# A change to a kernel

A Trainium2 kernel in raw Bass. Each change is traced through the code before it is run; then its result is given, and at the end why.

## The inputs

The reference program's inputs, by name, type and shape:

~~~text
L0_attn_query: float32 [1, 4096, 256]
L0_attn_Wq: float32 [256, 256]
L0_attn_bq: float32 [256]
L0_attn_Wk: float32 [256, 256]
L0_attn_bk: float32 [256]
L0_attn_Wv: float32 [256, 256]
L0_attn_bv: float32 [256]
L0_attn_Wo: float32 [256, 256]
L0_attn_bo: float32 [256]
L0_attn_gq: float32 [256]
L0_attn_betaq: float32 [256]
L0_attn_gk: float32 [256]
L0_attn_betak: float32 [256]
L0_attn_gv: float32 [256]
L0_attn_betav: float32 [256]
L0_attn_go: float32 [256]
L0_attn_betao: float32 [256]
L0_attn_scale: float32 []
L0_ffn_scale: float32 [256]
L0_ffn_centroids: float32 [8, 256]
L0_ffn_up_w: float32 [8, 256, 1024]
L0_ffn_down_w: float32 [8, 512, 256]
~~~

## The kernel

This version passes the check below. Parts that the changes do not touch are left out, as marked.

~~~python
from contextlib import ExitStack
import concourse.bass as bass
from concourse import mybir
ALU = mybir.AluOpType
ACT = mybir.ActivationFunctionType
AX = mybir.AxisListType
F32 = mybir.dt.float32
F32R = mybir.dt.float32r
BF16 = mybir.dt.bfloat16
I32 = mybir.dt.int32
U16 = mybir.dt.uint16
P = 128
N = 4096
D = 256
DC = D // P
NT = N // P
E = 8
HID = 512
HC = HID // P
ST = NT + E - 1
PAD = 16
CH = 4
CT = CH * P
NCH = NT // CH
YW = 3 * D + E
ROWA = 2 * D + 1
LN_EPS = 1e-5
RMS_EPS = 1e-6
G_, B_, BETA_, FS_, SCALE_ = 0, 8, 16, 24, 26
NV = 27
C_NEAR, C_TRI, C_PICK, C_SCAN, C_HEAD, C_SUM, C_END = 0, 384, 640, 896, 1024, 1152, 1280
def build(nc, x, wq, wk, wv, wo, vectors, centroids, up_w, down_w, consts, blocks, eye, out):
    with ExitStack() as ctx:
        sem = lambda name: ctx.enter_context(nc.semaphore(name))
        block_arena = [(nc.sbuf_base + 63) // 64 * 64]
        def place(name, shape, dt, at=None):
            size = 4 if dt in (F32, F32R, I32) else 2
            for n in shape[1:]:
                size *= n
            size = (size + 31) // 32 * 32
            if at is None:
                at = block_arena[0]
                block_arena[0] += size
            return nc.alloc_sbuf_tensor_at(name, shape, dt, offset=at), at
        up_raw, at_up = place("up_raw", [P, E, DC, 2 * HID], F32)
        up_lo, _ = place("up_lo", [P, E, DC, 2 * HID], F32R, at=at_up)
        down_sb, at_down = place("down_sb", [P, E, HC, D], F32)
        xs, _ = place("xs", [P, NT, D], F32, at=at_up)
# ... lines 49 to 55 left out
        up_hi, at_hi = place("up_hi", [P, E, DC, 2 * HID], F32R)
# ... lines 57 to 64 left out
        a_sp = [place(f"a_sp{k}", [P, DC, CT], F32R, at=at_w + 4096 * k)[0] for k in range(2)]
# ... lines 66 to 122 left out
        from_id = [place(f"from_id{k}", [P, 1], I32)[0] for k in range(4)]
# ... lines 124 to 131 left out
        neg16, _ = place("neg16", [P, 2], BF16)
        thr2, _ = place("thr2", [P, 2], F32)
        row_a = [place(f"row_a{k}", [P, ROWA], F32, at=at_xn[2 * k] if k < 2 else None)[0] for k in range(4)]
        row_s = [place(f"row_s{k}", [P, D], BF16)[0] for k in range(4)]
        over = [at_w]
        def over_weights(name, n, shape, dt=F32):
            made = []
            for k in range(n):
                made.append(place(f"{name}{k}", shape, dt, at=over[0])[0])
                over[0] += 4 * shape[1] * (shape[2] if len(shape) > 2 else 1)
            return made
        e_xh, e_xl = over_weights("e_xh", 2, [P, DC, P], F32R), over_weights("e_xl", 2, [P, DC, P], F32R)
        e_ht = over_weights("e_ht", 2, [P, HC, P])
        e_gate, e_act = over_weights("e_gate", 2, [P, HID]), over_weights("e_act", 2, [P, HID])
        e_g, e_z, e_o = over_weights("e_g", 2, [P, D]), over_weights("e_z", 2, [P, D]), over_weights("e_o", 4, [P, D])
        assert over[0] <= at_w_end, (over[0], at_w_end)
        assert block_arena[0] <= nc.sbuf_usable_end, (block_arena[0], nc.sbuf_usable_end)
        bank = [ctx.enter_context(nc.psum_tensor(f"bank{k}", [P, 512], F32)) for k in range(8)]
        rows_a = nc.dram_tensor("rows_a", (N, ROWA), F32, kind="Internal").ap()
        rows_s = nc.dram_tensor("rows_s", (N, D), BF16, kind="Internal").ap()
        slots = nc.dram_tensor("slots", (ST * P, 1), I32, kind="Internal").ap()
        near = cst[:, C_NEAR:C_TRI]
        tri = cst[:, C_TRI:C_PICK].rearrange("p (a b) -> p a b", a=2)
        pick = cst[:, C_PICK:C_SCAN]
        scan_tri = cst[:, C_SCAN:C_HEAD]
        head = cst[:, C_HEAD:C_SUM]
        sum_rows = cst[:, C_SUM:C_END]
        ld_w, ld_c, ld_b, x_loaded = sem("ld_w"), sem("ld_c"), sem("ld_b"), sem("x_loaded")
        x_copied, up_loaded, down_loaded = sem("x_copied"), sem("up_loaded"), sem("down_loaded")
        consts_set = sem("consts_set")
        vec_turned, w_turned, vec_kept, bias_mean = sem("vec_turned"), sem("w_turned"), sem("vec_kept"), sem("bias_mean")
        diag_made, rows_made, w_centred, w_high = sem("diag_made"), sem("rows_made"), sem("w_centred"), sem("w_high")
        setup_done, none_made, tables_made = sem("setup_done"), sem("none_made"), sem("tables_made")
        dve_n, pool_n = sem("dve_n"), sem("pool_n")
        group_n, aggr_done, norm_n, sq_done, out_n, neg_made, rows_clear = sem("group_n"), sem("aggr_done"), sem("norm_n"), sem("sq_done"), sem("out_n"), sem("neg_made"), sem("rows_clear")
        stats_done, rstd_done, xn_done, rms_put = sem("stats_done"), sem("rstd_done"), sem("xn_done"), sem("rms_put")
        xt_done, hi_done, lo_done = sem("xt_done"), sem("hi_done"), sem("lo_done")
        row_put = [sem(f"row_put{k}") for k in range(4)]
        qk_done, v_done, squared, rs_done = sem("qk_done"), sem("v_done"), sem("squared"), sem("rs_done")
        spiked, dots_done, var_n, st_n = sem("spiked"), sem("dots_done"), sem("var_n"), sem("st_n")
        sums_done, qt_done, qt_kept = sem("sums_done"), sem("qt_done"), sem("qt_kept")
        hot_done, ranks_done, pos_done, none_put, id_put, ids_back = (
            sem("hot_done"), sem("ranks_done"), sem("pos_done"), sem("none_put"), sem("id_put"), sem("ids_back"))
        m_done, cvec_done, sv_done = sem("m_done"), sem("cvec_done"), sem("sv_done")
        at_done, at_spiked, wo_done, wo_sq, wo_rs, s_made = (sem("at_done"), sem("at_spiked"), sem("wo_done"),
                                                            sem("wo_sq"), sem("wo_rs"), sem("s_made"))
        s_put = [sem(f"s_put{k}") for k in range(2)]
        got = [sem(f"got{k}") for k in range(4)]
        sent = [sem(f"sent{k}") for k in range(4)]
        ext_done, ext_kept, up_done, gate_done, act_done = (sem("ext_done"), sem("ext_kept"), sem("up_done"),
                                                          sem("gate_done"), sem("act_done"))
        up_high, up_split, last_split, ext_high = sem("up_high"), sem("up_split"), sem("last_split"), sem("ext_high")
        eht_done, eht_kept, down_done, z_done, g_done, sg_done, o_done = (
            sem("eht_done"), sem("eht_kept"), sem("down_done"), sem("z_done"), sem("g_done"), sem("sg_done"), sem("o_done"))
        def after(eng, s, count):
            if not isinstance(count, int) or count > 0:
                eng.wait_ge(s, count)
        def tile_of(buffer, t):
            return buffer[:, bass.ds(t, 1), :].rearrange("p a n -> p (a n)")
        def chain(eng, s):
            count = [0]
            def step(ins):
                count[0] += 1
                ins.then_inc(s, 1)
                eng.wait_ge(s, count[0])
            return step
        block = ctx.enter_context(nc.Block())
        @block.sync
        def _(sp):
# ... lines 201 to 207 left out
            sp.dma_start(blk_tab[:, :].bitcast(U16), blocks).then_inc(ld_b, 16)
            sp.dma_start(rows_a[:, D + 1:2 * D + 1], x).then_inc(x_copied, 16)
            sp.wait_ge(none_made, 1)
            sp.dma_start(slots.rearrange("(s p) a -> s (p a)", p=P), none[:, :]).then_inc(none_put, 16)
            sp.wait_ge(setup_done, 1)
            for e in range(0, E, 2):
                sp.dma_start(down_sb[:, e:e + 2, :, :],
                             down_w[e:e + 2].rearrange("e (c p) n -> p e c n", p=P)).then_inc(down_loaded, 16)
            for t in range(NT):
                sp.wait_ge(rms_put, t + 1)
                sp.dma_start(rows_a[t * P:(t + 1) * P, 0:D + 1], xn[t % 4][:, 0:D + 1]).then_inc(row_put[t % 4], 16)
            sp.wait_ge(xn_done, NT)
            sp.wait_ge(stats_done, NT)
            sp.wait_ge(sums_done, NT)
            sp.wait_ge(qt_done, NT)
            for e in range(E):
                sp.dma_start(up_raw[:, e, :, :], up_w[e].rearrange("(c p) n -> p c n", p=P)).then_inc(up_loaded, 16)
            for c in range(NCH):
                if c == NCH // 2:
                    sp.wait_ge(id_put, 16 * NT)
                    sp.dma_start(slot_id[:, :], slots.rearrange("(s p) a -> p (s a)", p=P),
                                 allow_slow_non_contiguous=True).then_inc(ids_back, 16)
                sp.wait_ge(s_made, CH * (c + 1))
                sp.dma_start(rows_s[c * CT:(c + 1) * CT, :].rearrange("(t p) n -> p t n", p=P),
                             s_out[c % 2][:, :, :]).then_inc(s_put[c % 2], 16)
        @block.tensor
        def _(pe):
# ... lines 235 to 267 left out
            def transpose_x(k, i):
                t, s = k + 4 * i, k % 2
                pe.wait_ge(xn_done, t + 1)
                for c in range(DC):
                    last = pe.transpose(bank[s][:, c * P:(c + 1) * P], xn[k % 4][:, c * P:(c + 1) * P], ident[:, :])
                last.then_inc(xt_done, 1)
            def project(k, i):
# ... lines 275 to 277 left out
                for b, c0, c1, done in ((2 + s, 0, 2 * D, qk_done), (4 + s, 2 * D, YW, v_done)):
# ... lines 279 to 292 left out
                    pe.matmul(bank[b][:, 0:cb - c0], b_pick[0:96, :], b_row[0:96, c0:cb],
                              start=False, stop=True).then_inc(done, 1)
            def accumulate(k, i):
                t = k + 4 * i
# ... lines 297 to 306 left out
                pe.matmul(bank[6][:, D:2 * D], pick[:, bass.ds(4 * t, P)], tile_of(v_sp, t + PAD),
                          start=False, stop=False, skip_group_check=True).then_inc(sums_done, 1)
            def step_a(k, i):
                if k < NT:
                    transpose_x(k, i)
                if 0 <= k - 1 < NT:
                    project(k - 1, i)
                if 0 <= k - 3 < NT:
                    accumulate(k - 3, i)
# ... lines 316 to 333 left out
            def attend(k, i):
                c = k + 2 * i
                pe.wait_ge(blk_ready, 16)
                for h in range(DC):
# ... lines 338 to 347 left out
                    for b in range(CH):
                        for n, d in enumerate((2, 4, 8, 16)):
                            for side in range(2):
                                at = PAD + b + (d if side else -d)
                                last = pe.matmul(ps[:, b * P:(b + 1) * P], tile_of(v_sp, CH * c + at)[:, hs],
                                                 tri[:, side, :], start=False,
                                                 stop=(b == CH - 1 and n == 3 and side == 1))
                    last.then_inc(at_done, 1)
            def project_out(k, i):
                c, s = k + 2 * i, k % 2
                pe.wait_ge(at_spiked, DC * (c + 1))
                for pair in range(2):
                    ps = bank[2 + 2 * s + pair]
                    after(pe, s_made, CH * (c - 2) + 2 * pair + 2)
                    for n in range(2):
                        tl = 2 * pair + n
                        o = ps[:, n * D:(n + 1) * D]
                        for m, w in enumerate((wo_hi, wo_lo)):
                            for h in range(DC):
                                pe.matmul(o, a_sp[s][:, h, tl * P:(tl + 1) * P], w[:, h, :],
                                          start=(m == 0 and h == 0), stop=False)
                        last = pe.matmul(o, b_pick[0:96, :], b_row[0:96, 3 * D:4 * D], start=False, stop=True)
                    last.then_inc(wo_done, 1)
            blk_ready = ld_b
            attend(0, 0)
# ... lines 373 to 376 left out
            for k in range(1, 4):
                attend(k, 0)
                project_out(k - 1, 0)
            with pe.Fori(0, NCH // 2 - 2) as i:
                for k in range(4, 6):
                    attend(k, i)
                    project_out(k - 1, i)
            project_out(NCH - 1, 0)
            def turn_rows(k, i):
                s = k + 4 * i
                pe.wait_ge(got[k % 4], 32 * (k // 4 + i + 1))
                after(pe, ext_kept, s)
                for c in range(DC):
                    last = pe.transpose(bank[4][:, c * P:(c + 1) * P], row_a[k % 4][:, c * P:(c + 1) * P], ident[:, :])
                last.then_inc(ext_done, 1)
            def turn_hidden(k, i):
                s = k + 4 * i
                pe.wait_ge(act_done, s + 1)
                after(pe, eht_kept, s)
                for c in range(HC):
                    last = pe.transpose(bank[5][:, c * P:(c + 1) * P], e_act[k % 2][:, c * P:(c + 1) * P], ident[:, :])
                last.then_inc(eht_done, 1)
            def expert_up(k, i):
                s = k + 4 * i
                e = pe.value_load(expert[0:1, bass.ds(s, 1)], min_val=0, max_val=E - 1)
                pe.wait_ge(ext_kept, s + 1)
                after(pe, act_done, s)
                hi, lo = (w[:, bass.ds(e, 1), :, :].rearrange("p a c n -> p (a c) n") for w in (up_hi, up_lo))
                for half in (1, 0):
                    for n, (left, w) in enumerate(((e_xh, hi), (e_xh, lo), (e_xl, hi))):
                        for c in range(DC):
                            last = pe.matmul(bank[2 + half][:, :], left[k % 2][:, c, :],
                                             w[:, c, half * HID:(half + 1) * HID],
                                             start=(n == 0 and c == 0), stop=(n == 2 and c == DC - 1))
                    last.then_inc(up_done, 1)
            def expert_down(k, i):
                s = k + 4 * i
                e = pe.value_load(expert[0:1, bass.ds(s, 1)], min_val=0, max_val=E - 1)
                pe.wait_ge(eht_kept, s + 1)
                after(pe, z_done, s - 1)
                w = down_sb[:, bass.ds(e, 1), :, :].rearrange("p a c n -> p (a c) n")
                for c in range(HC):
                    last = pe.matmul(bank[k % 2][:, 0:D], e_ht[k % 2][:, c, :], w[:, c, :],
                                     start=(c == 0), stop=(c == HC - 1))
                last.then_inc(down_done, 1)
            def step_c(k, i):
                if k < ST:
                    turn_rows(k, i)
                if 0 <= k - 2 < ST:
                    expert_down(k - 2, i)
                if 0 <= k - 1 < ST:
                    turn_hidden(k - 1, i)
                if k < ST:
                    expert_up(k, i)
            pe.wait_ge(pos_done, 2)
            pe.wait_ge(s_made, NT)
            pe.wait_ge(up_split, E - 1)
            pe.wait_ge(last_split, 1)
            pe.wait_ge(down_loaded, 16 * E // 2)
            for k in range(4):
                step_c(k, 0)
            with pe.Fori(0, (ST - 4) // 4) as i:
                for k in range(4, 8):
                    step_c(k, i)
            for k in range(ST // 4 * 4, ST + 2):
                step_c(k, 0)
        @block.scalar
        def _(act):
# ... lines 445 to 448 left out
            act.wait_ge(w_centred, 1)
            act.activation(w_hi[:, :, :], w_cen[:, :, 0:YW], ACT.Copy).then_inc(w_high, 1)
            act.activation(wo_hi[:, :, :], w_cen[:, :, YW:YW + D], ACT.Copy).then_inc(w_high, 1)
            def normalize(k, i):
                t = k + 4 * i
                act.wait_ge(rstd_done, k // 2 + 2 * i + 1)
                act.wait_ge(x_loaded, 16 * (k // 4 + i + 1))
                if k >= 4:
                    act.wait_ge(xt_done, t - 3)
                    act.wait_ge(row_put[k % 4], 16 * (k // 4 + i))
                act.activation(xn[k % 4][:, 0:D], tile_of(xs, t), ACT.Identity, bias=nmr[:, bass.ds(t, 1)],
                               scale=inv_std[:, bass.ds(t, 1), 0:1].rearrange("p a b -> p (a b)")).then_inc(xn_done, 1)
            def step_a(k, i):
                t, s = k + 4 * i, k % 2
                if k < NT:
                    act.wait_ge(xt_done, t + 1)
                    act.activation(x_hi[s][:, :, :], bank[s][:, 0:D].rearrange("p (c n) -> p c n", c=DC),
                                   ACT.Copy).then_inc(hi_done, 1)
                    for c in range(DC):
                        last = act.activation(sq[s][:, c, :], bank[s][:, c * P:(c + 1) * P], ACT.Square,
# ... lines 469 to 488 left out
            for k in range(NT - 4, NT + 1):
                step_a(k, 0)
            def squares_out(k, i):
                c, s = k + 2 * i, k % 2
                for pair in range(2):
                    act.wait_ge(wo_done, 2 * c + pair + 1)
                    for n in range(2):
                        m = 2 * pair + n
                        after(act, wo_sq, CH * (c - 1) + m + 1)
                        act.activation(junk[m][:, :], bank[2 + 2 * s + pair][:, n * D:(n + 1) * D], ACT.Square,
                                       accum_out=ss_out(c, m)).then_inc(wo_sq, 1)
            def ss_out(c, n):
                return ss[:, bass.ds(c * CH + n, 1), 3:4].rearrange("p a b -> p (a b)")
            def high_part(e):
                act.wait_ge(up_loaded, 16 * E)
                act.activation(up_hi[:, e, :, :], up_raw[:, e, :, :], ACT.Copy).then_inc(up_high, 1)
            for k in range(3):
                squares_out(k, 0)
            act.wait_ge(pos_done, 2)
            act.wait_ge(none_put, 16)
            high_part(0)
            act.wait_ge(at_done, DC * (NCH // 2))
            high_part(1)
            with act.Fori(0, NCH // 2 - 2) as i:
                for k in range(3, 5):
                    squares_out(k, i)
            squares_out(NCH - 1, 0)
            act.wait_ge(at_done, DC * NCH)
            for e in (E - 1, *range(2, E - 1)):
                high_part(e)
            def step_c(k, i):
                s, b = k + 4 * i, k % 2
                if k < ST:
                    act.wait_ge(ext_done, s + 1)
                    after(act, up_done, 2 * (s - 1))
                    for c in range(DC):
                        last = act.activation(e_xh[b][:, c, :], bank[4][:, c * P:(c + 1) * P], ACT.Copy,
                                              scale=vc[:, FS_ + c:FS_ + c + 1])
                    last.then_inc(ext_high, 1)
                if k >= 2:
                    act.wait_ge(z_done, s - 1)
                    after(act, sg_done, s - 3)
                    act.activation(e_g[b][:, :], e_z[b][:, :], ACT.Silu).then_inc(g_done, 1)
                if k < ST:
                    act.wait_ge(up_done, 2 * s + 1)
                    after(act, act_done, s - 1)
                    act.activation(e_gate[b][:, :], bank[3][:, :], ACT.Silu,
                                   scale=row_a[k % 4][:, D:D + 1]).then_inc(gate_done, 1)
            for k in range(4):
                step_c(k, 0)
# ... lines 539 to 544 left out
        def _(dve):
            V = nc.vector
# ... lines 547 to 552 left out
            last.then_inc(consts_set, 1)
            def stats(k, i, part=None):
                t = k + 4 * i
                m, v, into = mv2[:, k % 2, 0:1], mv2[:, k % 2, 1:2], tile_of(var_in, t)
# ... lines 557 to 563 left out
                if part in (None, 2):
                    dve.wait_ge(aggr_done, t + 1)
                    V.tensor_scalar(into[:, 0:1], v, LN_EPS, None, ALU.add).then_inc(var_n, 1)
                    V.tensor_scalar(neg_mean[:, bass.ds(t, 1)], m, -1.0, None, ALU.mult)
                if part in (None, 3):
                    dve.wait_ge(var_n, 2 * t + 1)
                    V.reciprocal(inv_var[:, bass.ds(t, 1)], into[:, 0:1]).then_inc(var_n, 1)
                if part in (None, 4):
                    dve.wait_ge(var_n, 2 * t + 2)
# ... lines 573 to 648 left out
            def low_part(k, i):
                t, s = k + 4 * i, k % 2
                dve.wait_ge(hi_done, t + 1)
                dve.wait_ge(sq_done, t + 1)
                V.tensor_tensor(x_lo[s][:, :, :], bank[s][:, 0:D].rearrange("p (c n) -> p c n", c=DC),
                                x_hi[s][:, :, :].bitcast(F32), ALU.subtract).then_inc(lo_done, 1)
            def spikes(k, i, n):
                t, s = k + 4 * i, k % 2
                r = tile_of(rs, t)
                source = bank[2 + s][:, n * D:(n + 1) * D] if n < 2 else bank[4 + s][:, 0:D]
                V.scalar_tensor_tensor(tile_of((q_sp, k_sp, v_sp)[n], t + (PAD if n == 2 else 0)), source,
                                       r[:, n:n + 1], thr[:, n * D:(n + 1) * D], ALU.mult, ALU.is_ge).then_inc(spiked, 1)
            def keep_dots(k, i):
                V.tensor_copy(tile_of(dots, k + 4 * i), bank[4 + k % 2][:, D:D + E + 1]).then_inc(dots_done, 1)
            def keep_qt(k, i):
                t = k + 4 * i
                dve.wait_ge(qt_done, t + 1)
                V.tensor_copy(q_t[:, :, bass.ds(t * P, P)],
                              bank[7][:, 0:P].bitcast(BF16).rearrange("p (c n) -> p c n", c=DC)).then_inc(qt_kept, 1)
# ... lines 668 to 700 left out
            step(V.tensor_copy(m_hi[:, :], m_f[:, :]))
            V.tensor_tensor(m_lo[:, :], m_f[:, :], m_hi[:, :], ALU.subtract).then_inc(m_done, 1)
            scale = vc[:, SCALE_:SCALE_ + 1]
            dve.wait_ge(cvec_done, 1)
# ... lines 705 to 708 left out
            A, B, HOT = ra[:, :, :], rb[:, :, :], hot[:, :, :]
# ... lines 710 to 715 left out
            step(V.scalar_tensor_tensor(A, A, -2.0, over_t(ny[:, :]), ALU.mult, ALU.add))
            step(V.tensor_tensor(A, A, over_e(rt[:, 0, :]), ALU.add))
            step(V.tensor_reduce(rt[:, 1, :], A, AX.X, ALU.min))
            step(V.tensor_tensor(B, A, over_e(rt[:, 1, :]), ALU.is_equal))
            step(V.scalar_tensor_tensor(B, B, -float(E), over_t(eidx[:, :]), ALU.mult, ALU.add))
            step(V.tensor_reduce(rt[:, 1, :], B, AX.X, ALU.min))
            step(V.tensor_scalar(rt[:, 1, :], rt[:, 1, :], float(E), None, ALU.add))
            step(V.tensor_tensor(HOT, over_t(eidx[:, :]), over_e(rt[:, 1, :]), ALU.is_equal))
            V.tensor_copy(hot16[:, :, :], HOT).then_inc(hot_done, 1)
            dve.wait_ge(ranks_done, 1)
            step(V.tensor_copy(A, bank[6][:, NT * E:2 * NT * E].rearrange("p (t e) -> p t e", e=E)))
            for e in range(E):
                last = V.tensor_tensor_scan(rb[:, :, e], ones32[:, 0:NT], ra[:, :, e], 0.0, ALU.mult, ALU.add)
            step(last)
            step(V.tensor_tensor(A, B, A, ALU.subtract))
            step(V.tensor_copy(r8[:, 0, :], rb[:, NT - 1, :]))
            step(V.tensor_tensor(A, bank[6][:, 0:NT * E].rearrange("p (t e) -> p t e", e=E), A, ALU.add))
            by_e = rb[:, :, :].rearrange("p t e -> p (t e)").rearrange("p (e t) -> p e t", e=E)
            step(V.tensor_tensor(by_e, r8[:, 0, :].unsqueeze(2).broadcast_to([P, E, NT]),
                                 lev[:, :].unsqueeze(1).broadcast_to([P, E, NT]), ALU.is_gt))
            step(V.tensor_reduce(r8[:, 1, :], by_e, AX.X, ALU.add))
            step(V.tensor_tensor_scan(r8[:, 2, :], ones32[:, 0:E], r8[:, 1, :], 0.0, ALU.mult, ALU.add))
            step(V.tensor_tensor(r8[:, 3, :], r8[:, 2, :], r8[:, 1, :], ALU.subtract))
            step(V.tensor_scalar(r8[:, 3, :], r8[:, 3, :], float(P), None, ALU.mult))
            step(V.tensor_tensor(A, A, over_t(r8[:, 3, :]), ALU.add))
            step(V.tensor_tensor(A, A, HOT, ALU.mult))
            step(V.tensor_reduce(rt[:, 2, :], A, AX.X, ALU.add))
            V.tensor_copy(pos[:, :], rt[:, 2, :]).then_inc(pos_done, 1)
            step(V.tensor_tensor(tcmp[:, :, :], r8[0:1, 2, :].unsqueeze(1).broadcast_to([1, ST, E]),
                                 tile_no[0:1, :].unsqueeze(2).broadcast_to([1, ST, E]), ALU.is_le))
            step(V.tensor_reduce(tex[:, :], tcmp[:, :, :], AX.X, ALU.add))
            V.tensor_scalar(expert[:, :], tex[:, :], float(E - 1), None, ALU.min).then_inc(pos_done, 1)
            def attention_spikes(k, i):
                c, s = k + 2 * i, k % 2
                after(dve, wo_done, 2 * (c - 1))
                for h in range(DC):
                    dve.wait_ge(at_done, DC * c + h + 1)
                    V.tensor_scalar(a_sp[s][:, h, :], bank[h][:, :], scale, thr2[:, h:h + 1], ALU.mult,
                                    ALU.is_ge).then_inc(at_spiked, 1)
            def output_spikes(k, i):
                c, s = k + 2 * i, k % 2
                if k >= 2:
                    dve.wait_ge(s_put[s], 16 * (k // 2 + i))
                for pair in range(2):
                    dve.wait_ge(wo_rs, 2 * c + pair + 1)
                    for n in range(2):
                        tl = 2 * pair + n
                        V.scalar_tensor_tensor(s_out[s][:, tl, :], bank[2 + 2 * s + pair][:, n * D:(n + 1) * D],
                                               tile_of(rs, c * CH + tl)[:, 3:4], thr[:, 3 * D:4 * D],
                                               ALU.mult, ALU.is_ge).then_inc(s_made, 1)
            def low_part_up(e, marks):
                dve.wait_ge(up_high, marks)
                V.tensor_tensor(up_lo[:, e, :, :], up_raw[:, e, :, :], up_hi[:, e, :, :].bitcast(F32),
                                ALU.subtract).then_inc(up_split, 1)
            for k in range(4):
                attention_spikes(k, 0)
                if k >= 1:
                    output_spikes(k - 1, 0)
            for e in range(2):
                low_part_up(e, e + 1)
            with dve.Fori(0, NCH // 2 - 2) as i:
                for k in range(4, 6):
                    attention_spikes(k, i)
                    output_spikes(k - 1, i)
            output_spikes(NCH - 1, 0)
            for e in range(2, E - 1):
                low_part_up(e, e + 2)
            def step_c(k, i):
                s, b = k + 4 * i, k % 2
                if k < ST:
                    dve.wait_ge(ext_high, s + 1)
                    after(dve, up_done, 2 * (s - 1))
                    for c in range(DC):
                        last = V.scalar_tensor_tensor(e_xl[b][:, c, :], bank[4][:, c * P:(c + 1) * P],
                                                      vc[:, FS_ + c:FS_ + c + 1], e_xh[b][:, c, :].bitcast(F32),
                                                      ALU.mult, ALU.subtract)
                    last.then_inc(ext_kept, 1)
                if 0 <= k - 2 < ST:
                    dve.wait_ge(down_done, s - 1)
                    after(dve, g_done, s - 3)
                    V.tensor_tensor(e_z[b][:, :], bank[b][:, 0:D], row_a[(k - 2) % 4][:, 0:D], ALU.add).then_inc(z_done, 1)
                if 0 <= k - 1 < ST:
                    dve.wait_ge(eht_done, s)
                    after(dve, down_done, s - 2)
                    V.tensor_copy(e_ht[1 - b][:, :, :], bank[5][:, :].rearrange("p (c n) -> p c n", c=HC)).then_inc(eht_kept, 1)
                if 0 <= k - 2 < ST:
                    dve.wait_ge(g_done, s - 1)
                    if k - 2 >= 4:
                        dve.wait_ge(sent[(k - 2) % 4], 16 * ((k - 2) // 4 + i))
                    o = e_o[(k - 2) % 4]
                    V.tensor_tensor(o[:, :], e_g[b][:, :], row_s[(k - 2) % 4][:, :], ALU.mult).then_inc(sg_done, 1)
                    dve.wait_ge(sg_done, s - 1)
                    V.tensor_tensor(o[:, :], o[:, :], row_a[(k - 2) % 4][:, D + 1:2 * D + 1], ALU.add).then_inc(o_done, 1)
                if k < ST:
                    dve.wait_ge(gate_done, s + 1)
                    dve.wait_ge(up_done, 2 * s + 2)
                    after(dve, eht_done, s - 1)
                    V.scalar_tensor_tensor(e_act[b][:, :], bank[2][:, :], row_a[k % 4][:, D:D + 1], e_gate[b][:, :],
                                           ALU.mult, ALU.mult).then_inc(act_done, 1)
            for k in range(4):
                step_c(k, 0)
            with dve.Fori(0, (ST - 4) // 4) as i:
                for k in range(4, 8):
                    step_c(k, i)
# ... lines 820 to 822 left out
        def _(pool):
            G = nc.gpsimd
            step = chain(pool, pool_n)
            def held(s, count):
                after(pool, s, count)
                pool.sem_inc(pool_passed, 1)
# ... lines 829 to 834 left out
            G.iota(tile_no[:, :], [[1, ST]], base=0, channel_multiplier=0, allow_small_or_imprecise_dtypes=True).then_inc(tables_made, 1)
            pool.wait_ge(ld_c, 16 * 4)
            G.tensor_scalar(neg16[:, :], sum_rows[:, 0:2], -16.0, None, ALU.mult).then_inc(neg_made, 1)
            def inverse_stds(pair):
                held(stats_done, 2 * (pair + 1))
                two = bass.ds(2 * pair, 2)
                G.tensor_tensor(inv_std[:, two, :], var_in[:, two, :], half_neg[:, :, :], ALU.pow).then_inc(group_n, 1)
                held(group_n, pair + 1)
                G.tensor_tensor(nmr[:, two], inv_std[:, two, 0:1].rearrange("p a b -> p (a b)"), neg_mean[:, two],
                                ALU.mult).then_inc(rstd_done, 1)
            def put_rms(k, i):
                t = k + 4 * i
                held(xn_done, t + 1)
                G.tensor_copy(xn[k % 4][:, D:D + 1],
                              inv_std[:, bass.ds(t, 1), 1:2].rearrange("p a b -> p (a b)")).then_inc(rms_put, 1)
            def norms(k, i):
                t, s = k + 4 * i, k % 2
                held(squared, 3 * (t + 1))
                held(rs_done, t - 1)
                G.tensor_tensor(pv[:, s, 0:3], tile_of(ss, t)[:, 0:3], eps3[:, :], ALU.add).then_inc(norm_n, 1)
                held(norm_n, t + 1)
                G.tensor_tensor(tile_of(rs, t)[:, 0:3], pv[:, s, 0:3], half_neg[:, :, :].rearrange("p a b -> p (a b)")[:, 0:3], ALU.pow).then_inc(rs_done, 1)
            def step_a(k, i, ahead):
                if k >= 1:
                    norms(k - 1, i)
                if k < NT:
                    put_rms(k, i)
                if ahead and k % 2 == 1:
                    inverse_stds(k // 2 + 2 * i + 3)
# ... lines 864 to 870 left out
            for k in range(NT - 8, NT + 1):
                step_a(k, 0, k < NT - 6)
            def number(c0, c1):
                for t in range(c0, c1):
                    G.indirect_dma_start(slots, bass.IndirectOffsetOnAxis(ap=pos[:, t:t + 1], axis=0),
                                         ids[:, t:t + 1], None, bounds_check=ST * P - 1,
                                         oob_is_err=False).then_inc(id_put, 16)
            def norms_out(k, i):
                c = k + 2 * i
                for pair in range(2):
                    of = lambda buffer: buffer[:, bass.ds(c * CH + 2 * pair, 2), 3:4].rearrange("p a b -> p (a b)")
                    held(wo_sq, CH * c + 2 * pair + 2)
                    held(wo_rs, 2 * c + pair - 1)
                    G.tensor_tensor(pv[:, pair, 0:2], of(ss), eps3[:, 0:2], ALU.add).then_inc(out_n, 1)
                    held(out_n, 2 * c + pair + 1)
                    G.tensor_tensor(of(rs), pv[:, pair, 0:2], half_neg[:, 0, :], ALU.pow).then_inc(wo_rs, 1)
            for k in range(4):
                pool.wait_ge(row_put[k], 16 * NT // 4)
            pool.wait_ge(xt_done, NT)
            for k in range(4):
                G.memset(row_a[k][:, :], 0.0)
                last = G.memset(row_s[k][:, :], 0.0)
            last.then_inc(rows_clear, 1)
            pool.wait_ge(pos_done, 1)
            pool.wait_ge(none_put, 16)
            number(0, NT // 2)
            norms_out(0, 0)
            number(NT // 2, NT)
            with pool.Fori(0, (NCH - 2) // 2) as i:
                for k in range(1, 3):
                    norms_out(k, i)
            norms_out(NCH - 1, 0)
            pool.wait_ge(up_high, 3)
            G.tensor_tensor(up_lo[:, E - 1, :, :], up_raw[:, E - 1, :, :], up_hi[:, E - 1, :, :].bitcast(F32),
                            ALU.subtract).then_inc(last_split, 1)
            def gather(k, i):
                s = k + 4 * i
                held(o_done, s - 3)
                G.tensor_copy(from_id[k % 4][:, :], slot_id[:, bass.ds(s, 1)]).then_inc(from_n, 1)
                held(from_n, s + 1)
                for rows, table in ((row_a, rows_a), (row_s, rows_s)):
                    G.indirect_dma_start(rows[k % 4][:, :], None, table,
                                         bass.IndirectOffsetOnAxis(ap=from_id[k % 4][:, :], axis=0),
                                         bounds_check=N - 1, oob_is_err=False).then_inc(got[k % 4], 16)
            def scatter(k, i):
                s = k + 4 * i
                if k >= 4:
                    held(sent[k % 4], 16 * (k // 4 + i))
                G.tensor_copy(to_id[k % 4][:, :], slot_id[:, bass.ds(s, 1)]).then_inc(to_n, 1)
                held(to_n, s + 1)
                held(o_done, s + 1)
                G.indirect_dma_start(out, bass.IndirectOffsetOnAxis(ap=to_id[k % 4][:, :], axis=0),
                                     e_o[k % 4][:, :], None, bounds_check=N - 1,
                                     oob_is_err=False).then_inc(sent[k % 4], 16)
            pool.wait_ge(ids_back, 16)
            pool.wait_ge(x_copied, 16)
            pool.wait_ge(rows_clear, 1)
            for k in range(2):
                pool.wait_ge(s_put[k], 16 * NCH // 2)
            for k in range(4):
                gather(k, 0)
            for k in range(4, 8):
                scatter(k - 4, 0)
                gather(k, 0)
            with pool.Fori(0, (ST - 11) // 4) as i:
                for k in range(8, 12):
                    scatter(k - 4, i)
                    gather(k, i)
            for k in range(36, ST):
                scatter(k - 4, 0)
                gather(k, 0)
            for k in range(ST - 4, ST):
                scatter(k, 0)
            for k in range(4):
                pool.wait_ge(sent[k], 16 * ((ST - k + 3) // 4))
_NAMES = {"x": "L0_attn_query", "wq": "L0_attn_Wq", "wk": "L0_attn_Wk", "wv": "L0_attn_Wv", "wo": "L0_attn_Wo",
          "centroids": "L0_ffn_centroids", "up_w": "L0_ffn_up_w", "down_w": "L0_ffn_down_w"}
_VECTORS = ["L0_attn_gq", "L0_attn_gk", "L0_attn_gv", "L0_attn_go", "L0_attn_bq", "L0_attn_bk", "L0_attn_bv",
# ... lines 949 to 951 left out
    def bias(dist):
        n = dist + 1
        level = 12 - np.floor(np.log2(n)).astype(np.int64)
        return np.where(n >= N - 1, 0, level)
# ... lines 956 to 986 left out
    return bits(consts), bits(blocks.transpose(1, 0, 2, 3).reshape(P, N)), np.eye(P, dtype=np.float32)
def kernel(**inputs):
# ... lines 989 to 995 left out
    rows = [_np.asarray(inputs[n]).reshape(DC, P) for n in _VECTORS]
# ... lines 997 to 1000 left out
    args = [nc.dram_tensor(f"in_{k}", arrays[k].shape, _mybir.dt.from_np(arrays[k].dtype), kind="ExternalInput").ap()
            for k in order]
    out = nc.dram_tensor("out_x", (N, D), F32, kind="ExternalOutput").ap()
# ... lines 1004 to 1007 left out
~~~

## The check

Each version is built for the chip and then run in the instruction-level simulator with its race detector on. The run must end, and the outputs must be finite and agree with the reference within bounds. A version can fail by a data race, a semaphore race, a deadlock, NaN or inf, wrong values, a read of memory that it has not written, or a refusal by the build. The simulator fills memory that was never written with NaN and refuses most reads of bytes that still belong to an earlier tile.

## Change 1, to the kernel above

~~~diff
--- before.py
+++ after.py
@@ -29,6 +29,10 @@
 G_, B_, BETA_, FS_, SCALE_ = 0, 8, 16, 24, 26
 NV = 27
 C_NEAR, C_TRI, C_PICK, C_SCAN, C_HEAD, C_SUM, C_END = 0, 384, 640, 896, 1024, 1152, 1280
+SPLITS = {4: [(0, 0), (0, 1), (1, 0)], 5: [(1, 1), (5, 0), (6, 0)], 6: [(7, 0), (2, 0)], 7: [(2, 1), (3, 0)],
+          8: [(7, 1), (3, 1), (6, 1), (4, 0), (4, 1), (5, 1)]}
+SPLIT_ORDER = [unit for c in sorted(SPLITS) for unit in SPLITS[c]]
+BY_POOL = [(7, 1), (6, 1)]
 def build(nc, x, wq, wk, wv, wo, vectors, centroids, up_w, down_w, consts, blocks, eye, out):
     with ExitStack() as ctx:
         sem = lambda name: ctx.enter_context(nc.semaphore(name))
@@ -142,8 +146,9 @@
             return made
         e_xh, e_xl = over_weights("e_xh", 2, [P, DC, P], F32R), over_weights("e_xl", 2, [P, DC, P], F32R)
         e_ht = over_weights("e_ht", 2, [P, HC, P])
+        e_o = over_weights("e_o", 4, [P, D])
         e_gate, e_act = over_weights("e_gate", 2, [P, HID]), over_weights("e_act", 2, [P, HID])
-        e_g, e_z, e_o = over_weights("e_g", 2, [P, D]), over_weights("e_z", 2, [P, D]), over_weights("e_o", 4, [P, D])
+        e_g, e_z = over_weights("e_g", 2, [P, D]), over_weights("e_z", 2, [P, D])
         assert over[0] <= at_w_end, (over[0], at_w_end)
         assert block_arena[0] <= nc.sbuf_usable_end, (block_arena[0], nc.sbuf_usable_end)
         bank = [ctx.enter_context(nc.psum_tensor(f"bank{k}", [P, 512], F32)) for k in range(8)]
@@ -176,11 +181,11 @@
         at_done, at_spiked, wo_done, wo_sq, wo_rs, s_made = (sem("at_done"), sem("at_spiked"), sem("wo_done"),
                                                             sem("wo_sq"), sem("wo_rs"), sem("s_made"))
         s_put = [sem(f"s_put{k}") for k in range(2)]
-        got = [sem(f"got{k}") for k in range(4)]
+        got_a, got_s = ([sem(f"{name}{k}") for k in range(4)] for name in ("got_a", "got_s"))
         sent = [sem(f"sent{k}") for k in range(4)]
         ext_done, ext_kept, up_done, gate_done, act_done = (sem("ext_done"), sem("ext_kept"), sem("up_done"),
                                                           sem("gate_done"), sem("act_done"))
-        up_high, up_split, last_split, ext_high = sem("up_high"), sem("up_split"), sem("last_split"), sem("ext_high")
+        up_high, up_split, pool_split, ext_high = sem("up_high"), sem("up_split"), sem("pool_split"), sem("ext_high")
         eht_done, eht_kept, down_done, z_done, g_done, sg_done, o_done = (
             sem("eht_done"), sem("eht_kept"), sem("down_done"), sem("z_done"), sem("g_done"), sem("sg_done"), sem("o_done"))
         def after(eng, s, count):
@@ -384,7 +389,7 @@
             project_out(NCH - 1, 0)
             def turn_rows(k, i):
                 s = k + 4 * i
-                pe.wait_ge(got[k % 4], 32 * (k // 4 + i + 1))
+                pe.wait_ge(got_a[k % 4], 16 * (k // 4 + i + 1))
                 after(pe, ext_kept, s)
                 for c in range(DC):
                     last = pe.transpose(bank[4][:, c * P:(c + 1) * P], row_a[k % 4][:, c * P:(c + 1) * P], ident[:, :])
@@ -430,8 +435,8 @@
                     expert_up(k, i)
             pe.wait_ge(pos_done, 2)
             pe.wait_ge(s_made, NT)
-            pe.wait_ge(up_split, E - 1)
-            pe.wait_ge(last_split, 1)
+            pe.wait_ge(up_split, 2 * E - len(BY_POOL))
+            pe.wait_ge(pool_split, len(BY_POOL))
             pe.wait_ge(down_loaded, 16 * E // 2)
             for k in range(4):
                 step_c(k, 0)
@@ -499,23 +504,19 @@
                                        accum_out=ss_out(c, m)).then_inc(wo_sq, 1)
             def ss_out(c, n):
                 return ss[:, bass.ds(c * CH + n, 1), 3:4].rearrange("p a b -> p (a b)")
-            def high_part(e):
-                act.wait_ge(up_loaded, 16 * E)
-                act.activation(up_hi[:, e, :, :], up_raw[:, e, :, :], ACT.Copy).then_inc(up_high, 1)
-            for k in range(3):
-                squares_out(k, 0)
-            act.wait_ge(pos_done, 2)
-            act.wait_ge(none_put, 16)
-            high_part(0)
-            act.wait_ge(at_done, DC * (NCH // 2))
-            high_part(1)
-            with act.Fori(0, NCH // 2 - 2) as i:
-                for k in range(3, 5):
-                    squares_out(k, i)
-            squares_out(NCH - 1, 0)
-            act.wait_ge(at_done, DC * NCH)
-            for e in (E - 1, *range(2, E - 1)):
-                high_part(e)
+            def high_parts(c):
+                for e, half in SPLITS[c]:
+                    act.activation(up_hi[:, e, half, :], up_raw[:, e, half, :], ACT.Copy).then_inc(up_high, 1)
+            for c in range(NCH):
+                squares_out(c % 2, c // 2)
+                if c == 3:
+                    act.wait_ge(up_loaded, 16 * E)
+                    act.wait_ge(pos_done, 2)
+                    act.wait_ge(none_put, 16)
+                if c + 1 in SPLITS and c < NCH - 1:
+                    act.wait_ge(at_done, DC * (c + 1) if c + 1 < 7 else DC * NCH)
+                    high_parts(c + 1)
+            high_parts(NCH)
             def step_c(k, i):
                 s, b = k + 4 * i, k % 2
                 if k < ST:
@@ -722,6 +723,14 @@
             step(V.tensor_scalar(rt[:, 1, :], rt[:, 1, :], float(E), None, ALU.add))
             step(V.tensor_tensor(HOT, over_t(eidx[:, :]), over_e(rt[:, 1, :]), ALU.is_equal))
             V.tensor_copy(hot16[:, :, :], HOT).then_inc(hot_done, 1)
+            def attention_spikes(k, i):
+                c, s = k + 2 * i, k % 2
+                after(dve, wo_done, 2 * (c - 1))
+                for h in range(DC):
+                    dve.wait_ge(at_done, DC * c + h + 1)
+                    V.tensor_scalar(a_sp[s][:, h, :], bank[h][:, :], scale, thr2[:, h:h + 1], ALU.mult,
+                                    ALU.is_ge).then_inc(at_spiked, 1)
+            attention_spikes(0, 0)
             dve.wait_ge(ranks_done, 1)
             step(V.tensor_copy(A, bank[6][:, NT * E:2 * NT * E].rearrange("p (t e) -> p t e", e=E)))
             for e in range(E):
@@ -745,17 +754,10 @@
                                  tile_no[0:1, :].unsqueeze(2).broadcast_to([1, ST, E]), ALU.is_le))
             step(V.tensor_reduce(tex[:, :], tcmp[:, :, :], AX.X, ALU.add))
             V.tensor_scalar(expert[:, :], tex[:, :], float(E - 1), None, ALU.min).then_inc(pos_done, 1)
-            def attention_spikes(k, i):
-                c, s = k + 2 * i, k % 2
-                after(dve, wo_done, 2 * (c - 1))
-                for h in range(DC):
-                    dve.wait_ge(at_done, DC * c + h + 1)
-                    V.tensor_scalar(a_sp[s][:, h, :], bank[h][:, :], scale, thr2[:, h:h + 1], ALU.mult,
-                                    ALU.is_ge).then_inc(at_spiked, 1)
             def output_spikes(k, i):
                 c, s = k + 2 * i, k % 2
-                if k >= 2:
-                    dve.wait_ge(s_put[s], 16 * (k // 2 + i))
+                if c >= 2:
+                    dve.wait_ge(s_put[s], 16 * (c // 2))
                 for pair in range(2):
                     dve.wait_ge(wo_rs, 2 * c + pair + 1)
                     for n in range(2):
@@ -763,23 +765,19 @@
                         V.scalar_tensor_tensor(s_out[s][:, tl, :], bank[2 + 2 * s + pair][:, n * D:(n + 1) * D],
                                                tile_of(rs, c * CH + tl)[:, 3:4], thr[:, 3 * D:4 * D],
                                                ALU.mult, ALU.is_ge).then_inc(s_made, 1)
-            def low_part_up(e, marks):
-                dve.wait_ge(up_high, marks)
-                V.tensor_tensor(up_lo[:, e, :, :], up_raw[:, e, :, :], up_hi[:, e, :, :].bitcast(F32),
-                                ALU.subtract).then_inc(up_split, 1)
-            for k in range(4):
-                attention_spikes(k, 0)
-                if k >= 1:
-                    output_spikes(k - 1, 0)
-            for e in range(2):
-                low_part_up(e, e + 1)
-            with dve.Fori(0, NCH // 2 - 2) as i:
-                for k in range(4, 6):
-                    attention_spikes(k, i)
-                    output_spikes(k - 1, i)
-            output_spikes(NCH - 1, 0)
-            for e in range(2, E - 1):
-                low_part_up(e, e + 2)
+            def low_parts(c):
+                for e, half in SPLITS[c]:
+                    if (e, half) not in BY_POOL:
+                        dve.wait_ge(up_high, SPLIT_ORDER.index((e, half)) + 1)
+                        V.tensor_tensor(up_lo[:, e, half, :], up_raw[:, e, half, :],
+                                        up_hi[:, e, half, :].bitcast(F32), ALU.subtract).then_inc(up_split, 1)
+            for c in range(1, NCH):
+                attention_spikes(c % 2, c // 2)
+                output_spikes((c - 1) % 2, (c - 1) // 2)
+                if c in SPLITS:
+                    low_parts(c)
+            output_spikes((NCH - 1) % 2, NCH // 2 - 1)
+            low_parts(NCH)
             def step_c(k, i):
                 s, b = k + 4 * i, k % 2
                 if k < ST:
@@ -802,6 +800,7 @@
                     dve.wait_ge(g_done, s - 1)
                     if k - 2 >= 4:
                         dve.wait_ge(sent[(k - 2) % 4], 16 * ((k - 2) // 4 + i))
+                    dve.wait_ge(got_s[(k - 2) % 4], 16 * ((k - 2) // 4 + i + 1))
                     o = e_o[(k - 2) % 4]
                     V.tensor_tensor(o[:, :], e_g[b][:, :], row_s[(k - 2) % 4][:, :], ALU.mult).then_inc(sg_done, 1)
                     dve.wait_ge(sg_done, s - 1)
@@ -891,27 +890,44 @@
                 G.memset(row_a[k][:, :], 0.0)
                 last = G.memset(row_s[k][:, :], 0.0)
             last.then_inc(rows_clear, 1)
-            pool.wait_ge(pos_done, 1)
-            pool.wait_ge(none_put, 16)
-            number(0, NT // 2)
-            norms_out(0, 0)
-            number(NT // 2, NT)
-            with pool.Fori(0, (NCH - 2) // 2) as i:
-                for k in range(1, 3):
-                    norms_out(k, i)
-            norms_out(NCH - 1, 0)
-            pool.wait_ge(up_high, 3)
-            G.tensor_tensor(up_lo[:, E - 1, :, :], up_raw[:, E - 1, :, :], up_hi[:, E - 1, :, :].bitcast(F32),
-                            ALU.subtract).then_inc(last_split, 1)
-            def gather(k, i):
+            def gather_a(k, i):
                 s = k + 4 * i
                 held(o_done, s - 3)
                 G.tensor_copy(from_id[k % 4][:, :], slot_id[:, bass.ds(s, 1)]).then_inc(from_n, 1)
                 held(from_n, s + 1)
-                for rows, table in ((row_a, rows_a), (row_s, rows_s)):
-                    G.indirect_dma_start(rows[k % 4][:, :], None, table,
-                                         bass.IndirectOffsetOnAxis(ap=from_id[k % 4][:, :], axis=0),
-                                         bounds_check=N - 1, oob_is_err=False).then_inc(got[k % 4], 16)
+                G.indirect_dma_start(row_a[k % 4][:, :], None, rows_a,
+                                     bass.IndirectOffsetOnAxis(ap=from_id[k % 4][:, :], axis=0),
+                                     bounds_check=N - 1, oob_is_err=False).then_inc(got_a[k % 4], 16)
+            def gather_s(k):
+                G.indirect_dma_start(row_s[k % 4][:, :], None, rows_s,
+                                     bass.IndirectOffsetOnAxis(ap=from_id[k % 4][:, :], axis=0),
+                                     bounds_check=N - 1, oob_is_err=False).then_inc(got_s[k % 4], 16)
+            def gather(k, i):
+                gather_a(k, i)
+                gather_s(k)
+            pool.wait_ge(pos_done, 1)
+            pool.wait_ge(none_put, 16)
+            done = 0
+            for c in range(NCH):
+                if c < 5:
+                    upto = min(NT, 4 + 8 * c)
+                    number(done, upto)
+                    done = upto
+                if c == 6:
+                    pool.wait_ge(ids_back, 16)
+                    pool.wait_ge(x_copied, 16)
+                    pool.wait_ge(rows_clear, 1)
+                    for k in range(4):
+                        gather_a(k, 0)
+                norms_out(c % 2, c // 2)
+            for e, half in BY_POOL:
+                pool.wait_ge(up_high, SPLIT_ORDER.index((e, half)) + 1)
+                G.tensor_tensor(up_lo[:, e, half, :], up_raw[:, e, half, :], up_hi[:, e, half, :].bitcast(F32),
+                                ALU.subtract).then_inc(pool_split, 1)
+            for k in range(2):
+                pool.wait_ge(s_put[k], 16 * NCH // 2)
+            for k in range(4):
+                gather_s(k)
             def scatter(k, i):
                 s = k + 4 * i
                 if k >= 4:
@@ -922,13 +938,6 @@
                 G.indirect_dma_start(out, bass.IndirectOffsetOnAxis(ap=to_id[k % 4][:, :], axis=0),
                                      e_o[k % 4][:, :], None, bounds_check=N - 1,
                                      oob_is_err=False).then_inc(sent[k % 4], 16)
-            pool.wait_ge(ids_back, 16)
-            pool.wait_ge(x_copied, 16)
-            pool.wait_ge(rows_clear, 1)
-            for k in range(2):
-                pool.wait_ge(s_put[k], 16 * NCH // 2)
-            for k in range(4):
-                gather(k, 0)
             for k in range(4, 8):
                 scatter(k - 4, 0)
                 gather(k, 0)
~~~

### Trace

1. The diff in order.
- Constants: `SPLITS`, `SPLIT_ORDER`, `BY_POOL`; the up-weight split becomes 16 units (e, half) of 1024 fp32 = 4096 B.
- `e_o` moves between `e_ht` and `e_gate` in the overlay at `at_w`.
- Semaphores: `got` becomes `got_a` and `got_s`; `last_split` becomes `pool_split`.
- PE: `turn_rows` waits on `got_a`; the entry to phase C waits for 14 and 2 splits.
- ACT: chunks unrolled, `high_parts` between them.
- DVE: `attention_spikes(0,0)` moves before `ranks_done`; chunks unrolled; `low_parts`; a `got_s` wait in `step_c`.
- Pool: numbering spread over chunks, `gather_a` at c == 6, two pool units, then `gather_s`.

2. Unit coverage. Groups 4, 5, 6, 7, 8 hold 3, 3, 2, 2, 6 = 16 units: 00 01 10 | 11 50 60 | 70 20 | 21 30 | 71 31 61 40 41 51. Every pair occurs once. ACT increments `up_high` in exactly that order. The pool waits for index+1: (7,1) is 11, (6,1) is 13. DVE makes 14 increments, and PE waits for `2 * E - len(BY_POOL)` = 14 and `pool_split` 2. Each subtraction reads `up_raw` and `up_hi` after the Copy of its own unit and writes `up_lo` over the same `up_raw` bytes; ACT's read is complete by that mark. Both inputs are SBUF, full partitions, legal on VectorE and GpSimd.

3. Unrolled index arithmetic. `squares_out(c % 2, c // 2)` restores c = k + 2i for all 8 chunks, and `norms_out` and `attention_spikes` likewise. For `output_spikes`, c=2 waits `s_put[0]` 16 (chunk 0), c=3 waits `s_put[1]` 16, c=7 waits 48 (chunks 1, 3, 5). The old `k >= 2` guard is replaced by `c >= 2`, needed because k is now 0 or 1. Counts agree.

4. Could `attention_spikes(0,0)` before `ranks_done` deadlock? It waits `at_done` 1 and 2. PE issues `attend(0, 0)` before the unseen lines 373-376, and DVE increments `hot_done` before it waits. Neither side needs the other's later step on the printed lines. `a_sp[0]` lies at `at_w`, 4096 B; whether routing buffers share it is in unseen placements. `high_part(0)` used to wait on `pos_done` 2 and `none_put`, which points to routing buffers under `up_hi`, not under `at_w`. No printed line contradicts the move.

5. ACT against DVE, c=3 to 4. ACT: `squares_out` 3 needs `wo_done` 8; PE reaches it after `attend` 4 and `at_spiked` 8. Then `up_loaded` 128, `pos_done` 2, `none_put` 16, `at_done` 8, three units. DVE at c=4 does spikes 4, output 3, then units 1..3. ACT's units need no DVE work later than that. Middle trip: ACT c=5 needs `wo_done` 12, from project 5 after attend 6; DVE c=6 provides spikes after `low_parts(5)`, whose marks 4..6 came at ACT c=4. Last: group 7 waits `at_done` 16; squares 6 needs project 6, issued after attend 7, so that wait is already satisfiable. DVE c=7 runs output 6 and then waits marks 9 and 10; ACT needs `wo_done` 14, and project 6 needs `s_made` 20 at most, given at DVE c=5. No cycle.

6. Do the early `up_hi` writes overwrite live attention data? `up_hi` is 64 KiB, and its overlay lines are left out, as is part of `attend`. The arithmetic can be tested for plausibility. Old code wrote expert 1 after `at_done` 8. A `v_sp` of 64 tiles × 512 B = 32 KiB from expert 1 on fits: chunk c reads tiles 4c and up. Unit (1,0) is tiles 0-7 and (1,1) is 8-15, both free after chunk 3. Unit (2,0) is 16-23; chunk 5 reads tile 20, chunk 6 starts at 24, and its gate is `at_done` 12, exactly chunks 0..5. Units (2,1) and (3,0) wait for 16. `q_t` as [DC, N] bf16 has 4 KiB per DC index and half sequence: a first-half unit frees after chunk 3, and the `half` 0 units of experts 5, 6, 7 go at 10 or 12, the `half` 1 units at the end. The fit is good, but (5,0) or (7,0) over another table stays unseen.

7. Numbering. Upper limits are 4, 12, 20, 28, 32 for c = 0..4, all 32 tiles once. SP at its c=4 waits `id_put` 512; the pool has issued all before `norms_out` 4, and needs nothing from SP's later puts. `output_spikes` 6 needs the chunk 4 put, which follows. At c == 6 the pool waits `ids_back`; SP needs `s_made` 16 and `id_put` for it, both upstream. No hang.

8. `gather_a` early. The reads of `rows_a` need columns 0..D from `row_put` and D+1.. from `x_copied`; the pool waited `row_put[k]` 128 for all k and now `x_copied`. Destination `row_a` was cleared, with `rows_clear` waited. The counts `s - 3` = -3..0 make no wait. `from_id[0..3]` survives to `gather_s`, since the next write is at s=4. `gather_s` reads `rows_s` after both `s_put` reach 64, all chunks.

9. Who lost the `s_put` ordering? Formerly PE's `got` implied every put had landed. Now slots 0 and 1 may run while chunks 6 and 7 are being put from `s_out`. Offsets from `at_w`: `e_xh` 0, `e_xl` 2048, `e_ht` 4096, `e_o` 8192-12288, `e_gate` 12288, `e_act` 16384, `e_g` 20480, `e_z` 22528, end 24576 as before. `a_sp` takes 0-8192; PE has finished reading it by `s_made` NT. Two `s_out` buffers are 2 × 2048 B, which would fit exactly under the moved `e_o`. `e_o` is first written after `dve.wait_ge(got_s[...])`, and `gather_s` follows both `s_put` waits, so this case is ordered. The placement of `s_out` itself is unseen.

10. Values of `got_s`: Fori k=4..7, i=0 gives slots 2,3,4,5 and waits 16,16,32,32; i=7 gives slots 30..33, values 128,128,144,144. Tail slot 38: 16*(9+1)=160. Right. Reuse: gather s waits `o_done` s-3, which includes slot s-4; `o_done` of that slot comes after DVE's `got_s` wait, and PE's `got_a` wait leads to it through `ext_done`, `ext_high`, `ext_kept`. So `row_a`, `row_s` and each semaphore have only one transfer outstanding, which avoids the shared-count hazard that the Trainium skill describes under "Why a DMA increments its semaphore by 16 and not by 1".

11. PSUM entering phase C: banks 2-5 were read by ACT and DVE before `s_made` 32; banks 0 and 1 before `at_spiked` 16. PE waits `s_made` NT. No bank conflict arises. Semaphores grow by four.

12. Weighing: no printed line gives a fault. The riskiest new access is the DVE write of `e_o` (with other phase C writes) while the last `s_out` puts may be open, closed by the `got_s` wait for `e_o`. Next are units (5,0), (6,0), (7,0) written during attention, gated by `at_done` but resting on unseen placements. If anything fails, a data race there is likeliest. The forecast is a pass.

Verdict before the run: it passes the check (chance of passing: 82 in 100).

### Result

The version passed the check.

## Why change 1 passed

A near version failed with a data race:

~~~text
RaceCondition: Single-core race (core 0)
WRITE(e_gate0_160) without proper synchronization with prior op READ(s_out0_68) that updates s_put0 to 64, but this WRITE only waited on s_put0 >= 48. The prior op is SDMA packets on HWDGE queue of SP (qSPDynamicHW) engines 0,1,2,3,4,5,6,7,8,9,10,11,12,13,14,15 (#66 on engine 0).
Prior Instruction I-294 :  SP DMACopy wait:S[s_made]>=28 out=[dt.bfloat16@rows_s_set+786432:[[256, 128], [32768, 4], [1, 256]]] in=[dt.bfloat16@s_out0_68_set:[[1024, 128], [256, 4], [1, 256]]] queue=qSPDynamicHW mode=Copy oob_is_err=True cce_op=AluOpType.bypass single_packet=False ant_dge_precooked=True  update:S[s_put0]+=16
[cut]
~~~

From that version to this one:

~~~diff
--- before.py
+++ after.py
@@ -147,6 +147,7 @@
         e_xh, e_xl = over_weights("e_xh", 2, [P, DC, P], F32R), over_weights("e_xl", 2, [P, DC, P], F32R)
         e_ht = over_weights("e_ht", 2, [P, HC, P])
+        e_o = over_weights("e_o", 4, [P, D])
         e_gate, e_act = over_weights("e_gate", 2, [P, HID]), over_weights("e_act", 2, [P, HID])
-        e_g, e_z, e_o = over_weights("e_g", 2, [P, D]), over_weights("e_z", 2, [P, D]), over_weights("e_o", 4, [P, D])
+        e_g, e_z = over_weights("e_g", 2, [P, D]), over_weights("e_z", 2, [P, D])
         assert over[0] <= at_w_end, (over[0], at_w_end)
         assert block_arena[0] <= nc.sbuf_usable_end, (block_arena[0], nc.sbuf_usable_end)
~~~

The change splits `got` into `got_a` and `got_s`, so PE's `turn_rows` waits only for the `rows_a` gather. Formerly `got` came after `pool.wait_ge(s_put[k], 16 * NCH // 2)`, which kept the `over_weights` buffers of phase C behind the last puts from `s_out`. Now `gather_a` runs at `c == 6`, and phase C can start while the puts of chunks 6 and 7 still read `s_out`.

What keeps it right is `e_o = over_weights("e_o", 4, [P, D])` placed right after `e_ht`. `e_o` fills 8192 to 12288 from `at_w`. Its first write follows `dve.wait_ge(got_s[(k - 2) % 4], ...)`, and `gather_s` is issued only after both `s_put` reach 64.

In the near version `e_gate` began at 8192. The message names that pair: WRITE `e_gate0` against I-294's read of `s_out0`, with `s_put0` waited only to 48. Offset 786432 is 6 × 512 × 256, the put of chunk 6. The 48 is the wait in `output_spikes` for chunk 6, covering chunks 0, 2 and 4. The `e_gate` write has no `got_s` wait before it.

The deciding rule comes from the message: an overlay write must be ordered after the DMA that reads those bytes. The exact address of `s_out` is in omitted lines; at 8192 to 12288 it is likely, since two buffers of 2048 B fit there.

On a chip. No chip run of this version is shown, and a pass in the simulator leaves that open.

The trace in hindsight. The forecast was right. Step 9 decided it: it recounted the overlay, noticed that the `got` ordering was gone, and closed `e_o` with the `got_s` wait. The message confirms its guess that `s_out0` overlaps bytes that `e_gate0` held in the near version. Step 5 is false in "DVE c=6 provides spikes after low_parts(5)": `project_out` for chunk 5 waits `at_spiked` 12, which DVE meets at c=5, before `low_parts(5)`; its conclusion of no cycle stands. Steps 4, 6 and 9 rested partly on omitted placements. The clean run settles, for the simulator, the doubts over `a_sp[0]` written early and over units (5,0), (6,0) and (7,0) during attention.

To carry over. When a change splits a semaphore or starts a phase earlier, list every overlay buffer of that phase and check that its first write still follows the last DMA reading the bytes beneath. A change in allocation order may be what restores that ordering.
